# A change to a kernel

A Trainium2 kernel in raw Bass. Each change is traced through the code before it is run; then its result is given, and at the end why.

## The inputs

The reference program's inputs, by name, type and shape:

~~~text
L0_attn_x: float32 [4, 2048, 256]
L0_attn_fwd_in_W: float32 [1024, 256]
L0_attn_fwd_conv_w: float32 [512, 4]
L0_attn_fwd_conv_b: float32 [512]
L0_attn_fwd_xproj_W: float32 [48, 512]
L0_attn_fwd_dt_W: float32 [512, 16]
L0_attn_fwd_dt_b: float32 [512]
L0_attn_fwd_A_log: float32 [512, 16]
L0_attn_fwd_D: float32 [512]
L0_attn_fwd_out_W: float32 [256, 512]
L0_attn_bwd_in_W: float32 [1024, 256]
L0_attn_bwd_conv_w: float32 [512, 4]
L0_attn_bwd_conv_b: float32 [512]
L0_attn_bwd_xproj_W: float32 [48, 512]
L0_attn_bwd_dt_W: float32 [512, 16]
L0_attn_bwd_dt_b: float32 [512]
L0_attn_bwd_A_log: float32 [512, 16]
L0_attn_bwd_D: float32 [512]
L0_attn_bwd_out_W: float32 [256, 512]
L0_attn_proj_W: float32 [256, 512]
L0_attn_proj_b: float32 [256]
L0_ffn_routing_W: float32 [8, 256]
L0_ffn_expert_bias: float32 [8]
L0_ffn_sW1: float32 [256, 128]
L0_ffn_sb1: float32 [128]
L0_ffn_sW2: float32 [128, 256]
L0_ffn_sb2: float32 [256]
L0_ffn_rW1: float32 [8, 256, 128]
L0_ffn_rb1: float32 [8, 128]
L0_ffn_rW2: float32 [8, 128, 256]
L0_ffn_rb2: float32 [8, 256]
~~~

## The kernel

This version passes the check below. Parts that the changes do not touch are left out, as marked.

~~~python
from contextlib import ExitStack
import numpy as np
import concourse.bass as bass
from concourse import mybir
F32 = mybir.dt.float32
ALU = mybir.AluOpType
ACT = mybir.ActivationFunctionType
AX = mybir.AxisListType
BATCH, SEQ, DM = 4, 2048, 256
DI, NST, TAPS, RANK = 512, 16, 4, 16
NEXP, HID = 8, 128
P = 128
T = 512
# ... lines 14 to 16 left out
NT = DI // P
STEPS = NT * NST
# ... lines 19 to 21 left out
UNIT = 256
EALL = NEXP + 1
XPM = 3 * NST
# ... lines 25 to 27 left out
P_GROUPS = 2
U_RING = 2
DA_VEC, DA_POOL = 3, 3
SUB = P // 4
# ... lines 32 to 34 left out
POOL_STEPS = [s for s in range(STEPS) if by_pool(s)]
VEC_K = {s: k for k, s in enumerate(VEC_STEPS)}
POOL_K = {s: k for k, s in enumerate(POOL_STEPS)}
def table(*entries):
    out = {}
    for slot, name in entries:
        out.setdefault(slot, []).append(name)
    return out
PE_SLOTS = table(
    (-5, "x0"), (-2, "c0"), (2, "x1"), (4, "c1"), (6, "x2"), (9, "c2"), (12, "x3"), (15, "c3"), (19, "z0"),
    (22, "xp"), (26, "dt0"), (28, "dt1"), (30, "dt2"), (32, "dt3"), (34, "w0"), (40, "z1"), (42, "w1"), (45, "z2"),
    (47, "w2"), (50, "z3"), (52, "w3"))
ORDER = [name for slot in sorted(PE_SLOTS) for name in PE_SLOTS[slot]]
EMPTIED_BY = {"x": "X", "c": "V", "z": "Z", "d": "D"}
PROJ_PE = {7: 0, 11: 1, 14: 2, 17: 3}
# ... lines 50 to 56 stand in the diff
GATE_AT = {3: 1, 0: 2, 1: 3, 2: 4}
POOL_SLOTS = table(
    (3, "hs0"), (3, "hl2"), (7, "hs1"), (7, "hl3"), (11, "hs2"), (15, "hs3"), (19, "hl0"), (23, "hl1"))
# ... lines 60 to 85 stand in the diff
    names = [name for s in sorted(slots) for name in slots[s]]
# ... lines 87 to 94 stand in the diff
                    yield 4 * r + k, name
def build(nc, a):
    with ExitStack() as ctx:
        def sb(name, shape, dt=F32):
            return ctx.enter_context(nc.sbuf_tensor(name, shape, dt))
        def sem(name):
            return ctx.enter_context(nc.semaphore(name))
        fw = sb("fw", [P, FW])
        in_w = fw[:, 0:4 * DI].rearrange("p (k c) -> p k c", k=2)
        conv_d = fw[:, 4 * DI:].rearrange("p (i k c) -> p i k c", i=NT, k=TAPS)
        skip_d = sb("skip_d", [P, 2, NT, P])
        xp_w = sb("xp_w", [P, 2, NT, XPM])
        thin = sb("thin", [P, 2, DI])
        dt_w = thin[32:32 + RANK + 1, :, :]
        b2 = thin[0:EALL, 0, 0:DM]
        proj_b = thin[64:65, 0, 0:DM]
        ones = thin[64:65, 1, 0:P]
        out_w = sb("out_w", [P, 2, NT, DM])
        wbuf = sb("wbuf", [P, EALL * DM])
        w1 = wbuf[:, :].rearrange("p (k e h) -> p k e h", k=2, e=EALL)
        w2_window = wbuf[:, :].rearrange("p (e m) -> p e m", e=EALL)
        router_w = sb("router_w", [P, 2, NEXP])
        b1 = sb("b1", [P, EALL])
        router_b = sb("router_b", [P, 2, NEXP])
        a_neg = sb("a_neg", [P, 2, STEPS])
        conv_b = sb("conv_b", [P, 2, NT])
        ident = sb("ident", [P, P])
        fold = sb("fold", [P, SUB])
        before = sb("before", [P, 2 * NEXP * NEXP])
# ... lines 124 to 143 left out
        stage = sb("stage", [P, 2, DM])
        def bank(name, n=1):
            return ctx.enter_context(nc.psum_tensor(name, [P, n * T], F32))
        b_ps = bank("b_ps")
        u_vec = bank("u_vec")
        da_pool = [bank(f"da_pool{k}") for k in range(DA_POOL)]
        y = bank("y")
        fb = bank("fb")
        mb = bank("mb")
# ... lines 153 to 164 left out
        LARGE = ((2, DM), (2, DM), (2, DM), (2, DM))
        SMALL = ((2, 2, 6), (2, 2, 2), (2, 2), (2, 2), (2, 2), (2, NEXP), (2 * NEXP,), (2 * NEXP,),
                 (2, NEXP, NEXP), (2, NEXP, NEXP), (2, NEXP), (2, NEXP), (2, EALL))
        small_size = sum(int(np.prod(shape)) for shape in SMALL)
        class ExpertSet:
            def __init__(self, k, large, hid, small, comb_t, mb):
# ... lines 171 to 174 left out
                self.hid, self.comb_t, self.mb = hid, comb_t, mb
                self.m_pe, self.m_act = sem(f"m_pe{k}"), sem(f"m_act{k}")
                self.m_dve, self.m_pool = sem(f"m_dve{k}"), sem(f"m_pool{k}")
                self.s_mload, self.s_out = sem(f"s_mload{k}"), sem(f"s_out{k}")
        large = [sb(f"large{n}", [P, *shape]) for n, shape in enumerate(LARGE)]
        set0 = ExpertSet(0, large, sb("hid", [P, EALL, UNIT]), carve(sb("small", [P, small_size]), *SMALL),
                         thin[0:EALL, 0, DM:DM + UNIT], mb)
# ... lines 182 to 187 left out
        tail_mb = [mb, fb, y, u_vec, b_ps, *da_pool]
        hid_size = EALL * UNIT
        tail_sets = [ExpertSet(1 + n, carve(tail_large[n], *LARGE), carve(tail_hid[n % 4], (EALL, UNIT))[0],
                               carve(tail_small[:, small_size * (n % 4):small_size * (n % 4 + 1)], *SMALL),
                               tail_hid[n % 4][0:EALL, hid_size:hid_size + UNIT], tail_mb[n]) for n in range(8)]
# ... lines 193 to 197 left out
        s_pe, s_act, s_dve, s_pool = sem("s_pe"), sem("s_act"), sem("s_dve"), sem("s_pool")
# ... lines 199 to 201 left out
        s_kept_dt, s_kept = sem("s_kept_dt"), [sem(f"s_kept{i}") for i in range(NT)]
        s_dt_s = [sem("s_dt_s0"), sem("s_dt_s1")]
        s_dtx_s = [sem("s_dtx_s0"), sem("s_dtx_s1")]
        s_w1, s_w2l = sem("s_w1"), sem("s_w2l")
        s_store = [sem("s_store0"), sem("s_store1")]
        s_passed = sem("s_passed")
        s_conv_b, s_w, s_w2, s_w3, s_wt = sem("s_conv_b"), sem("s_w"), sem("s_w2"), sem("s_w3"), sem("s_wt")
        s_set_pe, s_set_act, s_set_dve, s_set_pool = (sem(f"s_set_{e}") for e in ("pe", "act", "dve", "pool"))
        PER = {id(s_exp): STEPS, id(s_u_vec): len(VEC_STEPS), id(s_u): GROUPS, id(s_scan): STEPS, id(s_mul): GROUPS,
               id(s_sum): GROUPS, id(s_b_ps): GROUPS, id(s_keep): GROUPS, id(s_gate): NT, id(s_proj): NT,
               id(s_staged): NT, id(s_pe): len(PE_AT), id(s_act): len(ACT_AT), id(s_dve): len(DVE_AT),
               id(s_pool): len(POOL_AT), id(s_xload): 16, id(s_fw): 16, id(s_crow): 16, id(s_b): 16,
               id(s_store[0]): 32, id(s_store[1]): 32, id(s_w1): 16, id(s_w2l): 16}
        PER.update({id(x): 16 for x in (*s_c, s_kept_dt, *s_kept)})
        PER.update({id(x): 32 for x in (*s_dt_s, *s_dtx_s)})
# ... lines 217 to 222 stand in the diff
            k = 2 * win.j + win.d + off
            if not 2 * NCH <= k < 2 * NCHUNK:
                return None
            return Window(k // 2, k % 2, k // 2 // NCH, k // 2 % NCH)
        def following(win):
            k = 2 * win.j + win.d + 1
            if k >= 2 * NCHUNK - 1:
                return None
            return Window(k // 2, k % 2, k // 2 // NCH, k // 2 % NCH)
        class Window:
            def __init__(self, j, d, b=None, c=None, tail=None):
                self.j, self.d, self.b, self.c = j, d, b, c
                self.tail = tail is not None
                self.x = tail_sets[tail] if self.tail else set0
                self.index = 0 if j is None else 2 * j + d
# ... lines 238 to 244 left out
            def at(self, semaphore, place, off=0):
                per = PER[id(semaphore)]
                if self.j is None:
                    return (1 + off) * per + place
                return self.j * (2 * per) + ((self.d + 2 + off) * per + place)
            def unit(self, semaphore, place, off=0):
                per = PER[id(semaphore)]
                counter, step, first = self.number
                return counter * (step * per) + ((first + off) * per + place)
# ... lines 254 to 265 left out
        def _(sp):
# ... lines 267 to 269 left out
            sp.dma_start(xp_w[:, :, :, :], a["xp_w"]).then_inc(s_w, 16)
            sp.dma_start(dt_w, a["dt_w"]).then_inc(s_w, 16)
            sp.dma_start(a_neg[:, :, :], a["a_log"]).then_inc(s_w, 16)
            sp.dma_start(skip_d[:, :, :, :], a["skip_d"]).then_inc(s_w, 16)
            sp.dma_start(ident[:, :], a["ident"]).then_inc(s_w, 16)
            sp.dma_start(fold[:, :], a["fold"]).then_inc(s_w, 16)
            sp.dma_start(carry_tab[:, :], a["carry_tab"]).then_inc(s_w, 16)
            sp.dma_start(b_rows[:, 1, :, :].rearrange("p n t -> p (n t)").rearrange("p (d k c) -> p d k c", d=2, k=2),
                         a["out_w"]).then_inc(s_w2, 16)
# ... lines 279 to 281 left out
            for dst, name in ((router_w[:, :, :], "router_w"), (b1[:, :], "b1"), (b2, "b2"),
# ... lines 283 to 296 left out
            def put_rows(win):
                sp.wait_ge(s_act, win.at(s_act, ACT_AT["XP"]))
# ... lines 299 to 310 left out
            def keep_dt(win):
                sp.wait_ge(s_act, win.at(s_act, ACT_AT["SP"]))
                sp.dma_start(a["dt_d"][win.nd].rearrange("i p t -> p i t"), dt[:, :, :]).then_inc(s_kept_dt, 16)
            def keep_dtx(win, i):
                sp.wait_ge(s_dve, win.at(s_dve, DVE_AT[f"dx{i}"]))
                sp.dma_start(a["dtx_d"][win.nd, i], dt[:, i, :]).then_inc(s_kept[i], 16)
            def load_spread(win, i, off):
                sp.wait_ge(s_kept_dt, win.at(s_kept_dt, 16, off - 1))
                sp.wait_ge(s_kept[i], win.at(s_kept[i], 16, off - 1))
                used, which = (i - 2, off) if i >= 2 else (i + 2, off - 1)
                sp.wait_ge(s_scan, win.at(s_scan, NST * (used + 1), which))
                e = win.d if off == 0 else win.nd
                for dst, src, loaded in ((dt_s, a["dt_d"], s_dt_s), (dtx_s, a["dtx_d"], s_dtx_s)):
                    v = src[e, i].rearrange("(r c) t -> r (c t)", c=4)
                    sp.dma_start(dst[:, i % 2, :, :].rearrange("p c t -> p (c t)"),
                                 v.unsqueeze(1).broadcast_to([SUB, 4, 4 * T])).then_inc(loaded[i % 2], 16)
# ... lines 327 to 334 left out
            w0 = Window(None, 1)
            put_rows(w0)
            load_b(w0)
            keep_dt(w0)
            keep_dtx(w0, 0)
            load_spread(w0, 0, 1)
            load_front(w0)
            for i in range(1, NT):
                keep_dtx(w0, i)
            for q in range(4):
                load_c(w0, q)
            sp.wait_ge(s_set_pe, 2 * NT)
            def fetch(win):
                ex = win.x
                row = (win.b * NCH - 1 - win.c) * T + win.d * UNIT
                back = ((win.b - 1) * NCH + win.c + 1) * T + win.d * UNIT
                for dst, src, r in ((ex.s_a, a["part_f"], row), (ex.s_b, a["part_b"], back), (ex.s_x, a["x"], row)):
                    sp.dma_start(dst[:, :, :], src[bass.ds(r, UNIT), :].rearrange("(t p) m -> p t m", t=2)
                                 ).then_inc(ex.s_mload, 16)
            def unit_loads(win):
                ex = win.x
                sp.wait_ge(ex.m_act, win.unit(ex.m_act, MACT_AT["n1"], -1))
                settle(sp)
                sp.wait_ge(ex.m_pe, win.unit(ex.m_pe, MPE_AT["dn4"], -1))
# ... lines 359 to 364 left out
            def load_w2(win):
                ex = win.x
                sp.wait_ge(ex.m_pe, win.unit(ex.m_pe, MPE_AT["up4"]))
                settle(sp)
                sp.dma_start(wbuf[:, :], a["w2"]).then_inc(s_w2l, 16)
            def unit_store(win):
                ex = win.x
                sp.wait_ge(ex.m_act, win.unit(ex.m_act, MACT_AT["n3"]))
                settle(sp)
                row = (win.b * NCH - 1 - win.c) * T + win.d * UNIT
                sp.dma_start(a["out"][bass.ds(row, UNIT), :].rearrange("(t p) m -> p t m", t=2),
                             ex.x1[:, :, :]).then_inc(ex.s_out, 16)
            def part_store(win, t):
                dst, row = (a["part_b"], win.j * T) if win.d == 0 else (a["part_f"], win.j * T)
                sp.wait_ge(s_staged, win.at(s_staged, t + 1))
                settle(sp)
                sp.dma_start(dst[bass.ds(row + t * P, P), :], stage[:, t % 2, :]).then_inc(s_store[t % 2], 16)
            def window(win, experts):
                load_spread(win, 1, 0)
                gone, next_one = neighbour(win, -1), neighbour(win, 1)
                part_store(win, 0)
# ... lines 386 to 393 stand in the diff
                    load_b(win)
                load_spread(win, 3, 0)
                if not win.last:
                    keep_dt(win)
                    keep_dtx(win, 0)
                if experts:
                    load_w2(win)
                if not win.last:
                    keep_dtx(win, 1)
                    load_spread(win, 0, 1)
                    keep_dtx(win, 2)
                    load_front(win)
                    keep_dtx(win, 3)
                    for q in range(2):
                        load_c(win, q)
# ... lines 409 to 413 left out
            def rest_of_it():
# ... lines 415 to 421 left out
                sp.wait_ge(set0.m_pe, gone.unit(set0.m_pe, MPE_AT["dn4"]))
                sp.dma_start(wbuf[:, :], a["w1"]).then_inc(s_wt, 16)
                sp.dma_start(w2_tail[:, :, :], a["w2"].rearrange("p (e m) -> p e m", e=EALL)).then_inc(s_wt, 16)
# ... lines 425 to 432 left out
                for win in units[0:4]:
                    sp.wait_ge(win.x.m_act, win.unit(win.x.m_act, MACT_AT["n1"]))
# ... lines 435 to 443 left out
        def _(act):
            def front(win, name):
                d, nd = win.d, win.nd
                if name == "SX":
                    act.wait_ge(s_act, win.at(s_act, ACT_AT["V3"]))
                    v = xc[:, nd, :, :].rearrange("p a t -> p (a t)")
                    op = nc.scalar.activation(v, v, ACT.Silu)
                elif name == "SZ":
                    act.wait_ge(s_act, win.at(s_act, ACT_AT["Z3"]))
                    v = zs[:, nd, :, :].rearrange("p a t -> p (a t)")
                    op = nc.scalar.activation(v, v, ACT.Silu)
                elif name == "SP":
                    act.wait_ge(s_act, win.at(s_act, ACT_AT["D3"]))
                    v = dt[:, :, :].rearrange("p a t -> p (a t)")
                    op = nc.scalar.activation(v, v, ACT.Softplus)
                elif name == "XP":
                    act.wait_ge(s_pe, win.at(s_pe, PE_AT["xp"]))
                    act.wait_ge(s_crow, win.at(s_crow, 16, -1))
                    op = nc.scalar.copy(rows[0:XPM, :], front_bank(win, "xp")[0:XPM, :])
                else:
                    kind, i = name[0], int(name[1])
                    ps = front_bank(win, {"D": "dt", "X": "x", "V": "c", "Z": "z"}[kind] + name[1])[:, :]
                    if kind == "D":
                        act.wait_ge(s_pe, win.at(s_pe, PE_AT[f"dt{i}"]))
                        act.wait_ge(s_kept[i], win.at(s_kept[i], 16, -1))
                        op = nc.scalar.copy(dt[:, i, :], ps)
                    elif kind == "X":
# ... lines 471 to 473 left out
                        op = nc.scalar.copy(xi[:, i % 2, 3:3 + T], ps)
                    elif kind == "V":
                        act.wait_ge(s_pe, win.at(s_pe, PE_AT[f"c{i}"]))
                        op = nc.scalar.activation(xc[:, nd, i, :], ps, ACT.Identity, bias=conv_b[:, nd, i:i + 1])
                    else:
                        act.wait_ge(s_pe, win.at(s_pe, PE_AT[f"z{i}"]))
                        dst = zs[:, nd, i, :] if nd == 0 else zs[:, nd, i, ::-1]
                        op = nc.scalar.copy(dst, ps)
                op.then_inc(s_act, 1)
            def stage_out(win, t):
# ... lines 484 to 486 left out
                nc.scalar.copy(stage[:, t % 2, :], mb[:, 0:DM]).then_inc(s_staged, 1)
# ... lines 488 to 493 left out
            def b_to_psum(win, g):
# ... lines 495 to 497 left out
                nc.scalar.copy(b_ps[:, :], b_rows[:, win.d, g % 4, :]).then_inc(s_b_ps, 1)
            def expert(win, name):
                ex = win.x
                if name[0] == "n":
                    t = int(name[1])
                    act.wait_ge(ex.m_pool, win.unit(ex.m_pool, MPOOL_AT["k1" if t < 2 else "k2"]))
                    if t == 0 and not win.tail:
                        act.wait_ge(ex.s_out, win.unit(ex.s_out, 16, -1))
                    src, dst = (ex.s_a, ex.x1) if t < 2 else (ex.x1, ex.x1)
                    op = nc.scalar.activation(dst[:, t % 2, :], src[:, t % 2, :], ACT.Identity,
                                              scale=ex.rstd[:, t // 2, t % 2:t % 2 + 1],
                                              bias=ex.shift[:, t // 2, t % 2:t % 2 + 1])
                elif name == "xt":
                    act.wait_ge(ex.m_pe, win.unit(ex.m_pe, MPE_AT["tr"]))
                    op = nc.scalar.copy(ex.x1_t[:, :, :].rearrange("p k t -> p (k t)"), ex.mb[:, :])
                elif name == "sp":
                    act.wait_ge(ex.m_dve, win.unit(ex.m_dve, MDVE_AT["lc"]))
                    if not win.tail:
                        act.wait_ge(ex.m_pool, win.unit(ex.m_pool, MPOOL_AT["p1"], -1))
                    op = nc.scalar.activation(ex.soft[:, :], ex.logit[:, :, :].rearrange("p t e -> p (t e)"), ACT.Softplus)
                elif name == "SH":
# ... lines 519 to 527 stand in the diff
                    op = nc.scalar.activation(ex.hid[:, e, :], ex.mb[:, (e % 2) * UNIT:(e % 2 + 1) * UNIT], ACT.Identity,
                                              bias=b1[:, e:e + 1])
                op.then_inc(ex.m_act, 1)
            def window(win, experts):
                for s in range(STEPS):
                    i = s // NST
                    if s % NST == 0:
                        act.wait_ge(s_dt_s[i % 2], win.at(s_dt_s[i % 2], 16 * (i // 2 + 1)))
                    if s % 4 == 3:
                        g = (s - 7) // 4
                        keep(win, g % (STEPS // 4), 0 if g >= 0 else -1)
                    if by_pool(s):
                        k = POOL_K[s]
                        out = da_pool[(win.index * len(POOL_STEPS) + k) % DA_POOL][:, :]
                        old, off = POOL_STEPS[k - DA_POOL], 0 if k >= DA_POOL else -1
# ... lines 543 to 547 left out
                    nc.scalar.activation(out, dt_s[:, i % 2, s % 4, :], ACT.Exp,
                                         scale=a_neg[:, win.d, s:s + 1]).then_inc(s_exp, 1)
# ... lines 550 to 554 left out
                    for name in names:
                        if name != "SZ":
                            front(win, name)
                    gone = neighbour(win, -1)
                    if gone:
                        for name in MOE_ACT.get(STEPS + s, ()):
                            expert(gone, name)
                    if experts:
                        for name in MOE_ACT.get(s, ()):
                            expert(win, name)
                    if "SZ" in names:
                        front(win, "SZ")
            act.sem_inc(s_exp, 2 * STEPS)
            act.sem_inc(s_b_ps, 2 * GROUPS)
            act.sem_inc(s_keep, 2 * (STEPS // 4) - 1)
# ... lines 570 to 591 stand in the diff
                    expert(neighbour(last, -1), name)
                for t in range(4):
                    stage_out(last, t)
                for k, name in tail_order(TAIL_ACT):
                    expert(units[k], name)
            loops(act, window, rest_of_it)
        @block.gpsimd
        def _(pool):
            def front(win, name):
                nd = win.nd
                kind, k = name[:-1], int(name[-1])
                if kind == "hl":
                    nd = win.nd if k >= 2 else win.d
                    pool.wait_ge(s_pe, win.at(s_pe, PE_AT[f"c{(k - 2) % NT}"]))
                    pool.wait_ge(s_pool, win.at(s_pool, POOL_AT[f"hs{(k - 2) % NT}"]))
                    settle(pool)
                    op = nc.gpsimd.tensor_copy(xi[:, k % 2, 0:3], halo[:, nd, k, 0:3])
                else:
                    pool.wait_ge(s_act, win.at(s_act, ACT_AT[f"X{k}"]))
# ... lines 611 to 615 left out
            def expert(win, name):
                ex = win.x
                flat = "p t m -> p (t m)"
                if name == "a1":
# ... lines 620 to 622 left out
                elif name == "a2":
                    pool.wait_ge(ex.m_pool, win.unit(ex.m_pool, MPOOL_AT["a1"]))
                    op = nc.gpsimd.tensor_tensor(ex.s_a[:, :, :].rearrange(flat), ex.s_a[:, :, :].rearrange(flat),
                                                 ex.s_x[:, :, :].rearrange(flat), ALU.add)
                elif name[0] == "e":
                    k = int(name[1]) - 1
                    pool.wait_ge(ex.m_dve, win.unit(ex.m_dve, MDVE_AT["v1" if k == 0 else "v3"]))
                    settle(pool)
                    op = nc.gpsimd.tensor_scalar(ex.veps[:, k, :], ex.mv[:, k, :, 1], EPS, None, ALU.add)
                elif name[0] == "r":
# ... lines 633 to 635 left out
                elif name[0] == "k":
# ... lines 637 to 639 left out
                elif name[0] == "g":
                    k = int(name[1]) - 1
                    pool.wait_ge(ex.m_dve, win.unit(ex.m_dve, MDVE_AT["v1" if k == 0 else "v3"]))
                    op = nc.gpsimd.tensor_scalar(ex.shift[:, k, :], ex.mv[:, k, :, 0], -1.0, None, ALU.mult)
                elif name == "p1":
                    pool.wait_ge(ex.m_act, win.unit(ex.m_act, MACT_AT["sp"]))
                    op = nc.gpsimd.tensor_tensor(ex.root[:, :], ex.soft[:, :], half[:, :], ALU.pow)
                op.then_inc(ex.m_pool, 1)
            def times_b(win, g, off):
                i, q = divmod(g, 4)
# ... lines 650 to 668 left out
            def window(win, experts):
                gone = neighbour(win, -1)
                for s in range(STEPS):
# ... lines 672 to 679 left out
                    if gone:
                        for name in MOE_POOL.get(STEPS + s, ()):
                            expert(gone, name)
                    if experts:
                        for name in MOE_POOL.get(s, ()):
# ... lines 685 to 689 left out
            nc.gpsimd.memset(halo[:, :, :, :], 0.0).then_inc(s_set_pool, 1)
            nc.gpsimd.memset(xi[:, :, 0:3], 0.0).then_inc(s_set_pool, 1)
            nc.gpsimd.memset(half[:, :], 0.5)
            nc.gpsimd.memset(mhalf[:, :], -0.5)
            nc.gpsimd.memset(set0.comb[:, :, :], 1.0).then_inc(s_set_pool, 1)
            pool.wait_ge(s_set_dve, 6)
            w0 = Window(None, 1)
            for s in range(STEPS):
                for name in POOL_SLOTS.get(s, ()):
                    front(w0, name)
            for g in range(2):
                times_b(w0, g, 1)
            def rest_of_it():
                for name in ("g2", "e2", "r2", "k2"):
                    expert(neighbour(Window(NCHUNK, 0), -1), name)
# ... lines 705 to 711 stand in the diff
        def _(dve):
            def front(win, name):
                i = int(name[2])
                dve.wait_ge(s_pe, win.at(s_pe, PE_AT[f"w{i}"]))
                dve.wait_ge(s_act, win.at(s_act, ACT_AT["SP"]))
                dve.wait_ge(s_kept_dt, win.at(s_kept_dt, 16))
                nc.vector.tensor_tensor(dt[:, i, :], front_bank(win, f"w{i}")[:, :], dt[:, i, :], ALU.mult).then_inc(s_dve, 1)
            def gate(win, i):
                d, off = (win.d, 0) if i < 3 else (win.nd, -1)
                dve.wait_ge(s_sum, win.at(s_sum, 4 * (i + 1), off))
                dve.wait_ge(s_act, win.at(s_act, ACT_AT["SZ"], off - 1))
                zv = zs[:, d, i, :]
                nc.vector.tensor_tensor(zv, y[:, :] if d == 0 else y[:, ::-1], zv, ALU.mult).then_inc(s_gate, 1)
            def expert(win, name):
                ex = win.x
                kind, k = name[0], name[1]
                if kind == "b":
                    t = int(k)
                    if t < 2:
                        dve.wait_ge(ex.m_pool, win.unit(ex.m_pool, MPOOL_AT["a2"]))
                    else:
                        dve.wait_ge(ex.m_dve, win.unit(ex.m_dve, MDVE_AT["s2"]))
                    src = ex.s_a if t < 2 else ex.x1
                    op = nc.vector.bn_stats(ex.stats[:, t // 2, t % 2, :], src[:, t % 2, :])
                elif kind == "v":
                    t = int(k)
# ... lines 738 to 743 stand in the diff
                    own = ex.logit[:, :, :].unsqueeze(3).broadcast_to([P, 2, NEXP, NEXP])
                    pairs = 2 * NEXP * NEXP
                    same = ex.mb[:, pairs:2 * pairs]
                    if name == "lg":
                        dve.wait_ge(ex.m_pe, win.unit(ex.m_pe, MPE_AT["lg"]))
                        op = nc.vector.tensor_tensor(in_ps, in_ps, router_b[:, :, :], ALU.add)
                    elif name == "lc":
                        dve.wait_ge(ex.m_dve, win.unit(ex.m_dve, MDVE_AT["lg"]))
                        op = nc.vector.tensor_copy(ex.logit[:, :, :], in_ps)
                    elif name == "q1":
                        dve.wait_ge(ex.m_dve, win.unit(ex.m_dve, MDVE_AT["lc"]))
                        op = nc.vector.tensor_tensor(ex.cmp_gt[:, :, :, :], other, own, ALU.is_gt)
                    elif name == "q2":
                        dve.wait_ge(ex.m_dve, win.unit(ex.m_dve, MDVE_AT["lc"]))
                        op = nc.vector.tensor_tensor(same.rearrange("p (t e o) -> p t e o", t=2, e=NEXP), other, own,
                                                     ALU.is_equal)
                    elif name == "q3":
                        dve.wait_ge(ex.m_dve, win.unit(ex.m_dve, MDVE_AT["q2"]))
                        op = nc.vector.tensor_tensor(same, same, before[:, :], ALU.mult)
                    elif name == "q4":
                        dve.wait_ge(ex.m_dve, win.unit(ex.m_dve, MDVE_AT["q3"]))
                        gt = ex.cmp_gt[:, :, :, :].rearrange("p t e o -> p (t e o)")
                        op = nc.vector.tensor_tensor(gt, gt, same, ALU.add)
                    elif name == "q5":
                        dve.wait_ge(ex.m_dve, win.unit(ex.m_dve, MDVE_AT["q4"]))
                        op = nc.vector.tensor_reduce(ex.rank[:, :, :], ex.cmp_gt[:, :, :, :], AX.X, ALU.add)
                    else:
                        dve.wait_ge(ex.m_dve, win.unit(ex.m_dve, MDVE_AT["q5"]))
                        dve.wait_ge(ex.m_pool, win.unit(ex.m_pool, MPOOL_AT["p1"]))
# ... lines 773 to 775 left out
                elif kind == "m":
                    g = int(k)
                    dve.wait_ge(ex.m_pe, win.unit(ex.m_pe, MPE_AT[f"cb{g}"]))
                    dve.wait_ge(ex.m_act, win.unit(ex.m_act, MACT_AT["SH"]))
                    v = ex.hid[:, 2 * g:2 * g + 2, :].rearrange("p e t -> p (e t)")
                    op = nc.vector.tensor_tensor(v, v, ex.mb[:, :], ALU.mult)
                elif name == "s2":
                    dve.wait_ge(ex.m_pe, win.unit(ex.m_pe, MPE_AT["dn4"]))
                    v = ex.x1[:, :, :].rearrange("p t m -> p (t m)")
                    op = nc.vector.tensor_tensor(v, v, ex.mb[:, :], ALU.add)
                op.then_inc(ex.m_dve, 1)
            def times_b(win, s):
# ... lines 788 to 794 left out
                nc.vector.tensor_tensor(u_vec[:, :], b_ps[:, :], dtx_s[:, i % 2, s % 4, :],
                                        ALU.mult).then_inc(s_u_vec, 1)
            def scan(win, s):
# ... lines 798 to 802 left out
                if by_pool(s):
# ... lines 804 to 806 left out
                    da, u = da_pool[(win.index * len(POOL_STEPS) + POOL_K[s]) % DA_POOL][:, :], u_pool[:, 2 * (g % U_RING) + s % 4 - 2, :]
# ... lines 808 to 813 left out
            def window(win, experts):
# ... lines 815 to 817 left out
                for s in range(STEPS):
# ... lines 819 to 826 left out
                    if experts:
                        for name in MOE_DVE.get(s, ()):
                            expert(win, name)
            dve.sem_inc(s_scan, 2 * STEPS)
            dve.sem_inc(s_u_vec, 2 * len(VEC_STEPS))
            dve.sem_inc(s_gate, 2 * NT)
            dve.sem_inc(s_dve, PER[id(s_dve)])
            dve.sem_inc(set0.m_dve, len(MDVE_AT))
            nc.vector.memset(zs[:, 1, :, :].rearrange("p a t -> p (a t)"), 0.0).then_inc(s_set_dve, 1)
            nc.vector.memset(p[:, :, :].rearrange("p a t -> p (a t)"), 0.0).then_inc(s_set_dve, 1)
            nc.vector.memset(rows[:, :], 1.0).then_inc(s_set_dve, 1)
            nc.vector.memset(state[:, :, :].rearrange("p d k -> p (d k)"), 0.0).then_inc(s_set_dve, 1)
            nc.vector.memset(carry[:, :, :].rearrange("p d k -> p (d k)"), 1.0).then_inc(s_set_dve, 1)
            nc.vector.memset(ones, 1.0).then_inc(s_set_dve, 1)
            nc.vector.memset(h[:, :, T - 1], 0.0).then_inc(s_set_dve, 1)
            dve.wait_ge(s_set_dve, 7)
            dve.wait_ge(s_w, 7 * 16)
            w0 = Window(None, 1)
            for s in sorted(DVE_SLOTS):
# ... lines 846 to 852 stand in the diff
                for k, name in tail_order(TAIL_DVE):
                    expert(units[k], name)
            loops(dve, window, rest_of_it)
        @block.tensor
        def _(pe):
            def free_fb(win, name):
                k = ORDER.index(name)
                if win.j is None:
                    if k < 4:
                        return
                    last = ORDER[k - 4]
                else:
                    last = ORDER[k - 1]
                if last[0] == "w":
                    pe.wait_ge(s_dve, win.at(s_dve, DVE_AT[f"dx{last[1]}"], 0 if k else -1))
                else:
                    emptied = "XP" if last == "xp" else EMPTIED_BY[last[0]] + last[-1]
                    pe.wait_ge(s_act, win.at(s_act, ACT_AT[emptied], 0 if k else -1))
            def front(win, name):
# ... lines 872 to 874 left out
                if name[:2] == "dt":
                    i = int(name[2])
                    pe.wait_ge(s_act, win.at(s_act, ACT_AT["XP"]))
                    mm = nc.tensor.matmul(ps[:, :], dt_w[:, nd, i * P:(i + 1) * P], rows[32:32 + RANK + 1, :],
                                          start=True, stop=True)
                elif name[0] == "w":
                    mm = nc.tensor.matmul(ps[:, :], ident[:, :], xc[:, nd, int(name[1]), :], start=True, stop=True)
                elif name == "xp":
                    pe.wait_ge(s_act, win.at(s_act, ACT_AT["SX"]))
                    for k in range(NT):
                        mm = nc.tensor.matmul(ps[0:XPM, :], xp_w[:, nd, k, :], xc[:, nd, k, :],
                                              start=(k == 0), stop=(k == NT - 1))
                elif name[0] == "c":
                    i = int(name[1])
                    pe.wait_ge(s_act, win.at(s_act, ACT_AT[f"X{i}"]))
                    pe.wait_ge(s_pool, win.at(s_pool, POOL_AT[f"hl{i}"], 0 if i >= 2 else -1))
                    for k in range(TAPS):
                        mm = nc.tensor.matmul(ps[:, :], conv_d[:, i, k, :], xi[:, i % 2, k:k + T],
                                              start=(k == 0), stop=(k == TAPS - 1))
                else:
# ... lines 895 to 899 left out
                    for k in range(2):
                        mm = nc.tensor.matmul(ps[:, :], in_w[:, k, col:col + P], x_t[:, k, :],
                                              start=(k == 0), stop=(k == 1))
                mm.then_inc(s_pe, 1)
            def project(win, t):
                pd = win.nd
                pe.wait_ge(s_staged, win.at(s_staged, t))
                if t == 0:
                    if win.after_unit:
                        pe.wait_ge(set0.m_dve, win.unit(set0.m_dve, MDVE_AT["s2"], -1))
                    pe.wait_ge(s_gate, win.at(s_gate, GATE_AT[3]))
                if pd == 0:
                    nc.tensor.matmul(mb[:, 0:DM], ones, proj_b, start=True, stop=False)
                for k in range(NT):
                    mm = nc.tensor.matmul(mb[:, 0:DM], zs[:, pd, k, t * P:(t + 1) * P], out_w[:, pd, k, :],
                                          start=(k == 0 and pd == 1), stop=(k == NT - 1))
                mm.then_inc(s_proj, 1)
            def expert(win, name):
                ex = win.x
                if name == "tr":
                    pe.wait_ge(ex.m_act, win.unit(ex.m_act, MACT_AT["n1"]))
                    if not win.tail:
                        pe.wait_ge(ex.m_dve, win.unit(ex.m_dve, MDVE_AT["s2"], -1))
                        pe.wait_ge(s_staged, win.at(s_staged, NT))
                    for k in range(2):
                        for t in range(2):
                            mm = nc.tensor.transpose(ex.mb[:, k * UNIT + t * P:k * UNIT + (t + 1) * P],
                                                     ex.x1[:, t, k * P:(k + 1) * P], ident[:, :])
                elif name == "lg":
                    pe.wait_ge(ex.m_act, win.unit(ex.m_act, MACT_AT["xt"]))
                    for t in range(2):
                        for k in range(2):
                            mm = nc.tensor.matmul(ex.mb[:, t * NEXP:(t + 1) * NEXP], ex.x1_t[:, k, t * P:(t + 1) * P],
                                                  router_w[:, k, :], start=(k == 0), stop=(k == 1))
                elif name[:2] == "up":
                    g = int(name[2])
                    if g == 0:
                        pe.wait_ge(ex.m_dve, win.unit(ex.m_dve, MDVE_AT["q4"]))
                        if win.tail:
                            pe.wait_ge(s_wt, 32)
                        else:
                            pe.wait_ge(s_w1, win.unit(s_w1, 16))
                    else:
                        pe.wait_ge(ex.m_act, win.unit(ex.m_act, MACT_AT[f"h{2 * g - 1}"]))
                    for e in range(2 * g, min(2 * g + 2, EALL)):
                        for k in range(2):
                            mm = nc.tensor.matmul(ex.mb[:, (e % 2) * UNIT:(e % 2 + 1) * UNIT], w1[:, k, e, :],
                                                  ex.x1_t[:, k, :], start=(k == 0), stop=(k == 1))
                elif name == "ct":
                    pe.wait_ge(ex.m_dve, win.unit(ex.m_dve, MDVE_AT["q6"]))
                    pe.wait_ge(ex.m_act, win.unit(ex.m_act, MACT_AT["h8"]))
                    for t in range(2):
                        mm = nc.tensor.transpose(ex.mb[0:EALL, t * P:(t + 1) * P], ex.comb[:, t, :], ident[:, :])
# ... lines 953 to 959 stand in the diff
                        mm = nc.tensor.matmul(ex.mb[:, (e % 2) * UNIT:(e % 2 + 1) * UNIT],
                                              ident[0:EALL, e:e + 1].broadcast_to([EALL, P]), ex.comb_t,
                                              start=True, stop=True)
                else:
                    part = int(name[2])
                    w2 = w2_tail if win.tail else w2_window
                    if part == 0:
                        pe.wait_ge(ex.m_dve, win.unit(ex.m_dve, MDVE_AT["m3"]))
                        if not win.tail:
                            pe.wait_ge(s_w2l, win.unit(s_w2l, 16))
                    for piece in range(4 * part, 4 * part + 4):
                        t, e = divmod(piece, EALL + 1)
                        out = ex.mb[:, t * DM:(t + 1) * DM]
                        if e == 0:
                            mm = nc.tensor.matmul(out, ex.comb_t[:, t * P:(t + 1) * P], b2, start=True, stop=False)
                        else:
                            mm = nc.tensor.matmul(out, ex.hid[:, e - 1, t * P:(t + 1) * P], w2[:, e - 1, :],
                                                  start=False, stop=(e == EALL))
                mm.then_inc(ex.m_pe, 1)
            def add_up(win, g, off):
                i, q = divmod(g, 4)
                d = win.d if off == 0 else win.nd
                if q == 0:
                    pe.wait_ge(s_gate, win.at(s_gate, GATE_AT[(i - 1) % NT], off))
                    nc.tensor.matmul(y[:, :], skip_d[:, d, i, :], xc[:, d, i, :], start=True, stop=False)
                pe.wait_ge(s_mul, win.at(s_mul, g + 1, off))
                for c in range(4):
                    mm = nc.tensor.matmul(y[SUB * c:SUB * (c + 1), :], fold[:, :], p[:, 4 * (g % P_GROUPS) + c, :],
                                          start=False, stop=(q == 3))
                mm.then_inc(s_sum, 1)
# ... lines 990 to 1003 left out
                    if after:
                        for name in PE_SLOTS.get(s - STEPS, ()):
                            front(after, name)
            pe.sem_inc(s_sum, 2 * GROUPS - 2)
            pe.sem_inc(s_pe, PER[id(s_pe)])
            pe.sem_inc(s_proj, 2 * NT)
            pe.sem_inc(set0.m_pe, len(MPE_AT))
            pe.wait_ge(s_set_pool, 2)
            of = b_rows[:, 1, :, :].rearrange("p n t -> p (n t)").rearrange("p (d k c) -> p d k c", d=2, k=2)
            pf = da_vec[:, 0:2, :].rearrange("p a t -> p (a t)").rearrange("p (k m) -> p k m", k=4)
            w0 = Window(None, 1)
            for s in sorted(PE_SLOTS):
                for name in PE_SLOTS[s]:
                    if name == "xp":
# ... lines 1018 to 1038 stand in the diff
            for s in range(-STEPS, 0):
                for name in PE_SLOTS.get(s, ()):
                    front(Window(0, 0, 0, 0), name)
            def rest_of_it():
                last = Window(NCHUNK, 0)
                for g in (GROUPS - 2, GROUPS - 1):
                    add_up(last, g, -1)
                for t in range(4):
                    project(last, t)
                pe.wait_ge(s_staged, last.at(s_staged, NT))
                pe.wait_ge(s_set_pool, 3 + 4)
                for k, name in tail_order(TAIL_PE):
                    expert(units[k], name)
            loops(pe, window, rest_of_it)
def kernel(**inputs):
# ... lines 1054 to 1057 left out
    x = np.ascontiguousarray(L["attn_x"]).reshape(BATCH * SEQ, DM)
    both = lambda name: [L[f"attn_fwd_{name}"], L[f"attn_bwd_{name}"]]
    xb = L["attn_x"].reshape(BATCH, SEQ, DM)
# ... lines 1061 to 1067 left out
    xp = [np.concatenate([m[RANK + by_four], m[RANK + NST + by_four], m[:RANK]], 0).T for m in both("xproj_W")]
# ... lines 1069 to 1087 left out
    arrays = {
# ... lines 1089 to 1092 left out
        "skip_d": skip,
        "xp_w": tiles(xp),
        "dt_w": np.stack(dtw, 1),
        "a_log": np.stack([by_group(v) for v in both("A_log")], 1),
        "ident": np.eye(P, dtype=np.float32),
        "fold": np.repeat(np.eye(SUB, dtype=np.float32), 4, axis=0),
        "carry_tab": carry,
        "out_w": np.stack([m[:, y_order].reshape(2, P, DI).transpose(1, 0, 2) for m in both("out_W")], 1),
        "proj_w": L["attn_proj_W"].T.reshape(4, P, DM).transpose(1, 0, 2),
        "proj_b": L["attn_proj_b"][None],
        "w1": w1.reshape(EALL, 2, P, HID).transpose(2, 1, 0, 3).reshape(P, -1),
        "w2": np.concatenate([L["ffn_rW2"], L["ffn_sW2"][None]], 0).transpose(1, 0, 2).reshape(P, -1),
        "router_w": L["ffn_routing_W"].T.reshape(2, P, NEXP).transpose(1, 0, 2),
        "b1": np.concatenate([L["ffn_rb1"], L["ffn_sb1"][None]], 0).T,
        "b2": np.concatenate([L["ffn_rb2"], L["ffn_sb2"][None]], 0),
# ... lines 1108 to 1114 left out
    a["part_f"] = nc.dram_tensor("part_f", (NCHUNK * T, DM), F32, kind="Internal").ap()
    a["part_b"] = nc.dram_tensor("part_b", ((NCHUNK + 1) * T, DM), F32, kind="Internal").ap()
# ... lines 1117 to 1119 left out
    a["out"] = nc.dram_tensor("out", (BATCH * SEQ, DM), F32, kind="ExternalOutput").ap()
    build(nc, a)
    r = run_bass_kernel_spmd(nc, [{f"in_{k}": v for k, v in arrays.items()}], core_ids=[0])
    return r.results[0]["out"].reshape(BATCH, SEQ, DM)
~~~

## The check

Each version is built for the chip and then run in the instruction-level simulator with its race detector on. The run must end, and the outputs must be finite and agree with the reference within bounds. A version can fail by a data race, a semaphore race, a deadlock, NaN or inf, wrong values, a read of memory that it has not written, or a refusal by the build. The simulator fills memory that was never written with NaN and refuses most reads of bytes that still belong to an earlier tile.

## Change 1, to the kernel above

~~~diff
--- before.py
+++ after.py
@@ -50,7 +50,7 @@
 PROJ_ACT = {13: 0, 17: 1, 20: 2, 22: 3}
 ACT_SLOTS = table(
     (1, "X0"), (5, "V0"), (7, "X1"), (10, "V1"), (12, "X2"), (16, "V2"), (18, "X3"), (22, "V3"), (22, "SX"),
-    (25, "Z0"), (28, "XP"), (31, "D0"), (33, "D1"), (35, "D2"), (37, "D3"), (38, "SP"), (45, "Z1"), (50, "Z2"),
+    (25, "Z0"), (30, "XP"), (33, "D0"), (34, "D1"), (36, "D2"), (37, "D3"), (38, "SP"), (45, "Z1"), (50, "Z2"),
     (55, "Z3"), (58, "SZ"))
 DVE_SLOTS = table((39, "dx0"), (44, "dx1"), (49, "dx2"), (55, "dx3"))
 GATE_SLOTS = {5: 3, 21: 0, 37: 1, 53: 2}
@@ -60,26 +60,27 @@
 MOE_PE = table((20, "tr"), (21, "lg"), *[(s, f"up{g}") for g, s in enumerate((25, 27, 30, 37, 40))], (43, "ct"),
                *[(s, f"cb{g}") for g, s in enumerate((44, 47, 49, 51))],
                *[(s, f"dn{k}") for k, s in enumerate((53, 54, 55, 57, 58))])
-MOE_ACT = table((20, "n0"), (20, "n1"), (24, "xt"), (30, "h0"), (30, "h1"), (32, "h2"), (32, "h3"), (38, "sp"),
-                (39, "h4"), (39, "h5"), (42, "h6"), (42, "h7"), (45, "h8"), (46, "SH"), (47, "ct"),
+MOE_ACT = table((18, "n0"), (18, "n1"), (24, "xt"), (30, "h0"), (30, "h1"), (33, "h2"), (33, "h3"), (38, "sp"),
+                (39, "h4"), (39, "h5"), (42, "h6"), (42, "h7"), (45, "h8"), (46, "SH"),
                 (STEPS + 13, "n2"), (STEPS + 13, "n3"))
-MOE_DVE = table((14, "b0"), (14, "b1"), (14, "v0"), (14, "v1"), (24, "lg"), (24, "lc"), (24, "q1"),
-                (24, "q2"), (25, "q3"), (25, "q4"), (25, "q5"), (42, "q6"),
+MOE_DVE = table((11, "b0"), (11, "b1"), (11, "v0"), (11, "v1"), (24, "lg"), (24, "lc"), (24, "q1"),
+                (24, "q2"), (25, "q3"), (25, "q4"), (25, "q5"), (42, "q6"), (44, "ct"),
                 *[(s, f"m{g}") for g, s in enumerate((46, 48, 50, 52))], (60, "s2"),
                 (60, "b2"), (60, "b3"), (61, "v2"), (61, "v3"))
-MOE_POOL = table((3, "a1"), (7, "a2"), (11, "g1"), (11, "e1"), (11, "r1"), (11, "k1"), (35, "p1"),
+MOE_POOL = table((3, "a1"), (3, "a2"), (7, "g1"), (7, "e1"), (7, "r1"), (7, "k1"), (35, "p1"),
                  *[(STEPS + 3, x) for x in ("g2", "e2", "r2", "k2")])
 ROUNDS = ((1, 2), (0, 3))
 TAIL = ((0, "start"), (0, "up"), (0, "mix"), (1, "start"), (0, "down"), (1, "up"), (0, "end"),
         (1, "mix"), (1, "down"), (1, "end"))
+TAIL_OF_POOL = tuple((r, phase) for phase in ("start", "up", "end") for r in range(2))
 TAIL_PE = {"start": (("tr",),), "up": (("lg",), ("up0",), ("up1",), ("up2",), ("up3",), ("up4",)),
            "mix": (("ct",), ("cb0",), ("cb1",), ("cb2",), ("cb3",)), "down": (("dn0", "dn1", "dn2", "dn3", "dn4"),),
            "end": ()}
 TAIL_ACT = {"start": (("n0", "n1"), ("xt",)),
             "up": (("h0", "h1"), ("h2", "h3"), ("sp",), ("h4", "h5"), ("h6", "h7"), ("h8",)),
-            "mix": (("SH",), ("ct",)), "down": (), "end": (("n2", "n3"),)}
+            "mix": (("SH",),), "down": (), "end": (("n2", "n3"),)}
 TAIL_DVE = {"start": (("b0", "b1", "v0", "v1"),), "up": (("lg", "lc", "q1", "q2", "q3", "q4", "q5"), ("q6",)),
-            "mix": (("m0",), ("m1",), ("m2",), ("m3",)), "down": (("s2",),), "end": (("b2", "b3", "v2", "v3"),)}
+            "mix": (("ct",), ("m0",), ("m1",), ("m2",), ("m3",)), "down": (("s2",),), "end": (("b2", "b3", "v2", "v3"),)}
 TAIL_POOL = {"start": (("a1", "a2"), ("g1", "e1", "r1", "k1")), "up": (("p1",),), "mix": (), "down": (),
              "end": (("g2", "e2", "r2", "k2"),)}
 def places(slots):
@@ -87,8 +88,8 @@
     return {name: k + 1 for k, name in enumerate(names)}
 PE_AT, ACT_AT, DVE_AT, POOL_AT = (places(x) for x in (PE_SLOTS, ACT_SLOTS, DVE_SLOTS, POOL_SLOTS))
 MPE_AT, MACT_AT, MDVE_AT, MPOOL_AT = (places(x) for x in (MOE_PE, MOE_ACT, MOE_DVE, MOE_POOL))
-def tail_order(phases):
-    for r, phase in TAIL:
+def tail_order(phases, order=TAIL):
+    for r, phase in order:
         for group in phases[phase]:
             for k in range(4):
                 for name in group:
@@ -217,6 +218,7 @@
         for x in (set0, *tail_sets):
             PER.update({id(x.m_pe): len(MPE_AT), id(x.m_act): len(MACT_AT), id(x.m_dve): len(MDVE_AT),
                         id(x.m_pool): len(MPOOL_AT), id(x.s_mload): 48, id(x.s_out): 16})
+        out_w_ps = (b_ps, *da_pool)
         def front_bank(win, name):
             return (fb, u_vec, mb, y)[ORDER.index(name) % 4] if win.j is None else fb
         def neighbour(win, off):
@@ -386,8 +388,8 @@
                 if gone:
                     unit_store(gone)
                 part_store(win, 1)
+                load_spread(win, 2, 0)
                 part_store(win, 2)
-                load_spread(win, 2, 0)
                 part_store(win, 3)
                 if not win.last:
                     put_rows(win)
@@ -519,9 +521,6 @@
                     act.wait_ge(ex.m_act, win.unit(ex.m_act, MACT_AT["h8"]))
                     v = ex.hid[:, :, :].rearrange("p e t -> p (e t)")
                     op = nc.scalar.activation(v, v, ACT.Silu)
-                elif name == "ct":
-                    act.wait_ge(ex.m_pe, win.unit(ex.m_pe, MPE_AT["ct"]))
-                    op = nc.scalar.copy(ex.comb_t, ex.mb[0:EALL, 0:UNIT])
                 else:
                     e = int(name[1:])
                     act.wait_ge(ex.m_pe, win.unit(ex.m_pe, MPE_AT[f"up{e // 2}"]))
@@ -570,22 +569,23 @@
             act.sem_inc(s_act, PER[id(s_act)])
             act.sem_inc(s_staged, 2 * NT)
             act.sem_inc(set0.m_act, len(MACT_AT))
+            act.wait_ge(s_w, 7 * 16)
+            av = a_neg[:, :, :].rearrange("p d s -> p (d s)")
+            nc.scalar.activation(av, av, ACT.Exp).then_inc(s_set_act, 1)
+            act.wait_ge(s_set_act, 1)
+            nc.scalar.mul(av, av, -1.0).then_inc(s_set_act, 1)
             act.wait_ge(s_conv_b, 16)
             act.wait_ge(s_set_dve, 6)
             w0 = Window(None, 1)
             for s in range(STEPS):
                 for name in ACT_SLOTS.get(s, ()):
                     front(w0, name)
-                    if name == "SZ":
-                        act.wait_ge(s_w, 7 * 16)
-                        av = a_neg[:, :, :].rearrange("p d s -> p (d s)")
-                        nc.scalar.activation(av, av, ACT.Exp).then_inc(s_set_act, 1)
-                        act.wait_ge(s_set_act, 1)
-                        nc.scalar.mul(av, av, -1.0).then_inc(s_set_act, 1)
-                        for k in range(2 * NT):
-                            act.wait_ge(s_set_pe, k + 1)
-                            nc.scalar.copy(out_w[:, k // NT, k % NT, :],
-                                           (mb if k % 2 else y)[:, 0:DM]).then_inc(s_set_act, 1)
+                    if name == "SP":
+                        for i in range(NT):
+                            act.wait_ge(s_set_pe, 2 * i + 2)
+                            at = 2 * (i % 2)
+                            nc.scalar.copy(out_w[:, i // 2, at:at + 2, :].rearrange("p k m -> p (k m)"),
+                                           out_w_ps[i][:, :]).then_inc(s_set_act, 1)
             def rest_of_it():
                 last = Window(NCHUNK, 0)
                 for name in ("n2", "n3"):
@@ -705,7 +705,7 @@
                 pool.wait_ge(s_scan, Window(NCHUNK, 0).at(s_scan, STEPS, -1))
                 for win in units[0:4]:
                     nc.gpsimd.memset(win.x.comb[:, :, :], 1.0).then_inc(s_set_pool, 1)
-                for k, name in tail_order(TAIL_POOL):
+                for k, name in tail_order(TAIL_POOL, TAIL_OF_POOL):
                     expert(units[k], name)
             loops(pool, window, rest_of_it)
         @block.vector
@@ -738,6 +738,9 @@
                     dve.wait_ge(ex.m_dve, win.unit(ex.m_dve, MDVE_AT[f"b{t}"]))
                     settle(dve)
                     op = nc.vector.bn_aggr(ex.mv[:, t // 2, t % 2, :], ex.stats[:, t // 2, t % 2, :])
+                elif name == "ct":
+                    dve.wait_ge(ex.m_pe, win.unit(ex.m_pe, MPE_AT["ct"]))
+                    op = nc.vector.tensor_copy(ex.comb_t, ex.mb[0:EALL, 0:UNIT])
                 elif kind in "lq":
                     in_ps = ex.mb[:, 0:2 * NEXP].rearrange("p (t e) -> p t e", t=2)
                     other = in_ps.unsqueeze(2).broadcast_to([P, 2, NEXP, NEXP])
@@ -846,7 +849,7 @@
                 for name in DVE_SLOTS[s]:
                     front(w0, name)
             dve.wait_ge(s_w3, 5 * 16)
-            dve.wait_ge(s_set_act, 2 + 2 * NT)
+            dve.wait_ge(s_set_act, 2 + NT)
             def rest_of_it():
                 gate(Window(NCHUNK, 0), 3)
                 dve.wait_ge(s_scan, Window(NCHUNK, 0).at(s_scan, STEPS, -1))
@@ -953,7 +956,7 @@
                 elif name[:2] == "cb":
                     g = int(name[2])
                     if g == 0:
-                        pe.wait_ge(ex.m_act, win.unit(ex.m_act, MACT_AT["ct"]))
+                        pe.wait_ge(ex.m_dve, win.unit(ex.m_dve, MDVE_AT["ct"]))
                     else:
                         pe.wait_ge(ex.m_dve, win.unit(ex.m_dve, MDVE_AT[f"m{g - 1}"]))
                     for e in (2 * g, 2 * g + 1):
@@ -1018,21 +1021,20 @@
                         pe.wait_ge(s_w, 7 * 16)
                         pe.wait_ge(s_set_dve, 7)
                     front(w0, name)
-                    if name == "w3":
+                    if name[0] == "x" and name != "xp":
+                        i = int(name[1])
                         pe.wait_ge(s_w2, 3 * 16)
-                        pe.wait_ge(s_act, w0.at(s_act, ACT_AT["Z3"]))
-                        pe.wait_ge(s_dve, w0.at(s_dve, DVE_AT["dx3"]))
-                        for k in range(2 * NT):
-                            d, i = divmod(k, NT)
-                            if k >= 2:
-                                pe.wait_ge(s_set_act, 2 + k - 1)
+                        for k in (2 * i, 2 * i + 1):
+                            d, at = divmod(k, NT)
                             for m in range(2):
-                                mm = nc.tensor.matmul((mb if k % 2 else y)[:, 0:DM], of[:, d, m, i * P:(i + 1) * P],
-                                                      pf[:, 2 * d + m, :], start=(m == 0), stop=(m == 1))
+                                mm = nc.tensor.matmul(out_w_ps[i][:, k % 2 * DM:(k % 2 + 1) * DM],
+                                                      of[:, d, m, at * P:(at + 1) * P], pf[:, 2 * d + m, :],
+                                                      start=(m == 0), stop=(m == 1))
                             mm.then_inc(s_set_pe, 1)
-                        pe.wait_ge(s_set_act, 2 + 2 * NT)
-                        nc.tensor.matmul(y[:, :], ident[:, :], skip_d[:, 0, :, :].rearrange("p i c -> p (i c)"),
-                                         start=True, stop=False)
+            pe.wait_ge(s_act, w0.at(s_act, ACT_AT["Z3"]))
+            pe.wait_ge(s_dve, w0.at(s_dve, DVE_AT["dx3"]))
+            nc.tensor.matmul(y[:, :], ident[:, :], skip_d[:, 0, :, :].rearrange("p i c -> p (i c)"),
+                             start=True, stop=False)
             pe.wait_ge(s_w3, 5 * 16)
             pe.wait_ge(s_set_pool, 3)
             pe.wait_ge(s_set_dve, 7)
~~~

### Trace

1. Hunks in order.
   - ACT_SLOTS: XP to 30, D0 to D2 to 33, 34, 36; s_act order unchanged.
   - MOE_ACT: n0/n1 at 18, h2/h3 at 33, "ct" dropped. MOE_DVE: b/v group at 11, new "ct" at 44. MOE_POOL: a2 at 3, g1/e1/r1/k1 at 7.
   - Tail: TAIL_OF_POOL is added, "ct" goes from TAIL_ACT to TAIL_DVE, and tail_order takes an order.
   - out_w_ps = (b_ps, da_pool0..2), four banks.
   - SP: load_spread(win, 2, 0) goes before part_store(win, 2).
   - ACT loses the comb_t copy. Its a_neg exp/mul moves to the front of setup. The out_w copies become four of 512 columns after "SP".
   - Pool's tail uses TAIL_OF_POOL.
   - DVE gains the comb_t copy and waits s_set_act for 2 + NT.
   - PE: cb0 waits m_dve "ct". The out_w products follow x0..x3 in setup, and the y seed goes after the setup loop.

2. Setup products. After x_i, k = 2i and 2i+1 go to out_w_ps[i], columns (k%2)*256 onward. For i=0: k=0,1, d=0, at=0,1. For i=2: k=4,5, d=1, at=0,1. For i=3: k=6,7, d=1, at=2,3. ACT copies bank i into `out_w[:, i // 2, at:at + 2, :]` with at = 2*(i%2), giving the same pairs: (0;0,1), (0;2,3), (1;0,1), (1;2,3). Sizes are 2*256 = 512 on both sides. Each half of a bank is a finished group before the next start=True, and that flag clears bits, not data, as the Trainium skill's PSUM page states. Values hold.

3. Counts there. s_set_pe still gets 8 increments. ACT waits for 2, 4, 6, 8, and SP's `sp.wait_ge(s_set_pe, 2 * NT)` is still 8. s_set_act gets 2 from exp/mul and 4 from copies, making 6 = 2 + NT, which DVE awaits. The sources in b_rows[:, 1] and da_vec are covered by `pe.wait_ge(s_w2, 3 * 16)`; ACT has seen s_set_pe 8 before any window writes da_vec. The banks b_ps and da_pool are next written by ACT itself after its copies.

4. Removed waits. PE no longer waits on s_set_act. Does ACT still know that the a_neg mul has finished before window exps read it as scale? The Vector engine page says that AWS's compiler treats a same-engine read after write as needing a semaphore. In setup, SX runs `act.wait_ge(s_act, win.at(s_act, ACT_AT["V3"]))`, and V3 is issued after the mul on the strict FIFO ScalarE. Its increment therefore follows the mul. The exp itself waits s_w 7*16, and seven s_w DMAs are printed. Bank y: the last setup user is z3 (ORDER index 19, 19%4 = 3), emptied by Z3, and the seed waits for Z3 and dx3. Both hold.

5. The comb_t copy on DVE. It reads mb[0:9, 0:256] and writes thin[0:9], fp32 from PSUM to SBUF, legal for VectorE. It waits m_pe "ct". cb0 waits m_dve "ct" before overwriting mb. The previous unit's readers ended at dn4, which DVE's s2 awaited. Ordered.

6. Does DVE at slot 44 lock the window? "ct" needs PE slot 43, which needs h8 at ACT 45. PE slot 42 issues w1, and free_fb makes it wait for Z1 at ACT 45. DVE's dx1 at 44 waits for w1. DVE 44 therefore leaned on ACT 45's front before the change too; h8 follows Z1 in the same ACT slot and needs only up4 from PE 40. No cycle in the printed lines.

7. Pool slot 7 now waits for v1 at DVE slot 11; earlier it was 11 against 14. For DVE to scan steps 10 and 11, Pool must have issued u group 2 by slot 7. Formerly group 3 was needed by slot 11, the same distance in groups. The ring waits inside scan and times_b are left out, so only the group distance can be compared. The "gone" names of slot 3 (g2..k2) precede a1/a2 in issue order, matching the m_pool places. g1 writes shift[:, 0] while n2/n3 read shift[:, 1], which are disjoint.

8. n0 at ACT 18 waits s_out of the gone unit. The store needs n3 at ACT 13, and SP needs only part_store(win, 0) before it, staged at ACT 13. The SP swap of load_spread(2) and part_store(2) adds no printed dependence on ACT 18. It closes.

9. The Pool tail. TAIL_OF_POOL expands to (0,start), (1,start), (0,up), (1,up), (0,end), (1,end). With tail_order yielding 4*r + k, Pool issues: a1/a2 for units 0..3; g1,e1,r1,k1 for units 0..3; a1/a2 for units 4..7; g1 for unit 4, and so on; only after k1 of unit 7 comes p1 for unit 0. Does anything needed by unit 4's g1 depend on unit 0's p1?

10. Unit 4's g1 runs `pool.wait_ge(ex.m_dve, win.unit(ex.m_dve, MDVE_AT["v1" if k == 0 else "v3"]))`. Tail sets have their own m_dve semaphores, and only DVE's expert() for unit 4 raises that one. v1 has place 4 (b0, b1, v0, v1).

11. DVE's tail still uses the default TAIL: (0,start), (0,up), (0,mix), (1,start). Its (0,up) holds `("lg", ..., "q5"), ("q6",)`. q6 of unit 0 runs `dve.wait_ge(ex.m_pool, win.unit(ex.m_pool, MPOOL_AT["p1"]))`, with no exception for the tail. Pool places are a1 1, a2 2, g1 3, e1 4, r1 5, k1 6, p1 7. After (0,start), unit 0's m_pool has had 6 increments, and the seventh is p1. DVE stops at q6 of unit 0.

12. Cycle: DVE q6(unit 0) waits for Pool p1(unit 0). In Pool's in-order stream p1 stands behind g1(unit 4). g1 waits for v1(unit 4), which stands in DVE's stream behind q6(unit 0). Could the count be met another way? The printed sem_inc on DVE names set0.m_dve alone, and the tail sets are distinct objects 1..8. The old Pool order put (0,up) before (1,start), which kept this open. Lines defining `units` and `number` are left out, but the printed `units[0:4]` and the 4*r + k indexing fit distinct units.

13. Elsewhere in the tail: ACT's "mix" keeps SH, and DVE's "mix" starts with ct, which waits for PE ct. This matches PE's order, though it is never reached after q6.

14. Weighing: setup arithmetic, banks and window waits close in the printed lines, with only the unseen ring waits of step 7 open. The tail cycle needs no particular timing; it arises on every schedule once the loops end. The forecast is that the run stalls in the tail, with DVE at q6 and Pool at the second round's g1.

Verdict before the run: it deadlocks (chance of passing: 4 in 100).

### Result

The version deadlocked.

~~~text
DeadlockException: Deadlock detected!
simulate(): machine quiescent with 19 timeline(s) still parked — deadlock:
  core 0 I-11816: parked on SemWait { wait: SyncWait { sync_type: semaphore, id: 133, ant_name: Some("m_pool5"), wait_mode: sem_ge_imm, wait_value: Some(6), wait_reg: None }, receive_overhead_ns: 8 }
  core 0 I-16493: parked on SemWait { wait: SyncWait { sync_type: semaphore, id: 132, ant_name: Some("m_dve5"), wait_mode: sem_ge_imm, wait_value: Some(4), wait_reg: None }, receive_overhead_ns: 35 }
[cut]
~~~

## Trying a fix

Step 12 found this cycle. The shown waits fit unit 4's likely set: m_dve5 at 4 is v1, awaited by Pool's g1; m_pool5 at 6 is k1, awaited by ACT's n0. The rest is cut. `TAIL_OF_POOL` must put round 0's p1 before round 1's start.

~~~diff
--- before.py
+++ after.py
@@ -73,5 +73,5 @@
 TAIL = ((0, "start"), (0, "up"), (0, "mix"), (1, "start"), (0, "down"), (1, "up"), (0, "end"),
         (1, "mix"), (1, "down"), (1, "end"))
-TAIL_OF_POOL = tuple((r, phase) for phase in ("start", "up", "end") for r in range(2))
+TAIL_OF_POOL = ((0, "start"), (0, "up"), (1, "start"), (1, "up"), (0, "end"), (1, "end"))
 TAIL_PE = {"start": (("tr",),), "up": (("lg",), ("up0",), ("up1",), ("up2",), ("up3",), ("up4",)),
            "mix": (("ct",), ("cb0",), ("cb1",), ("cb2",), ("cb3",)), "down": (("dn0", "dn1", "dn2", "dn3", "dn4"),),
~~~

Pool now issues p1 for units 0 to 3 before unit 4's g1, so q6 can pass and DVE reaches v1 of unit 4. Round 1's p1 still precedes round 0's g2, as DVE's (1, "up") precedes (0, "end"). Each unit's m_pool places stay the same. DVE's new "ct" follows q6 and precedes m0 in both the places and the tail. The remaining risk is a race or a wrong value that the stall hid. Chance of passing: 88 in 100.

The patched version passed the check.

The run confirms that the tail ends and that no race or wrong value was hidden behind the stall; the patched version was not run on a chip. The patch cures the fault by removing the crossed waits. The try's sentence that round 0's `p1` must come before round 1's start asks for more than the cycle does: only `g1` of unit 4, which waits for `v1`, has to stand behind `p1` of units 0 to 3. It gives up part of the change: Pool again issues its tail names in the order of `TAIL`, so round 1's `a1` and `a2` no longer come before round 0's `p1`. The match of unit 4 to set 5 rests on the left-out definition of `units`, as "likely" says.

## Why change 1 failed

The deciding rule is in the code: streams issued in order, with crossed waits, cannot move. Before the change Pool followed `TAIL`, which put (0,"up") before (1,"start") on Pool as on DVE, and that protected these lines. The Trainium skill's page on debugging hangs names an unsatisfiable set of semaphore waits as a cause of hangs, so a chip would hang too (not run).

The trace in hindsight. The forecast was right, and steps 9 to 12 decided it.

Step 8 is false in "SP needs only part_store(win, 0) before it": `load_spread(win, 1, 0)` also stands before it, with waits on the previous window's counts. The end of that step is unharmed.

Step 7 rested on left-out ring waits, and step 12 on the left-out definition of `units`. The patched version keeps the window slots, the setup products and the comb_t copy on DVE, and its pass settles the doubt of step 7 for the simulator only. On `units`, the message fits the assumption of step 12.

To carry over. When one engine's issue order over several units is changed alone, interleave it with each partner's order and look for a cycle. A result that another engine waits for may stand behind a wait, but not where what that wait needs itself stands behind the other engine's wait for the result, directly or through further engines. The order that passed still has round 0's `g2` behind round 1's `p1`, and no cycle follows, because DVE and ACT also issue (1, "up") before (0, "end").
